# A change to a kernel

A Trainium2 kernel in raw Bass. Each change is traced through the code before it is run; then its result is given, and at the end why.

## The inputs

From the reference program:

~~~python
kernel_name = 'mk_xattn_ffn_d1_seqx_r4_1ec210'
~~~

The reference program's inputs, by name, type and shape:

~~~text
x: float32 [4, 512, 512]
ctx_512: float32 [4, 1601, 128]
L0_xattn_Wq: float32 [2048, 512]
L0_xattn_w_kc_q: float32 [16, 128, 384]
L0_xattn_w_kc_kv: float32 [16, 128, 128]
L0_xattn_W_qr: float32 [16, 384, 64]
L0_xattn_W_kr: float32 [16, 128, 64]
L0_xattn_Wo: float32 [512, 2048]
L0_ffn_router_w: float32 [512, 8]
L0_ffn_router_b: float32 [8]
L0_ffn_expert_w: float32 [8, 512, 512]
L0_ffn_expert_b: float32 [8, 512]
L0_ffn_proj_w: float32 [512, 512]
L0_ffn_proj_b: float32 [512]
L0_ffn_norm_w: float32 [512]
~~~

## The kernel

This version passes the check below. Parts that the changes do not touch are left out, as marked.

~~~python
from contextlib import ExitStack
import numpy as np
import concourse.bass as bass
from concourse import mybir
F32 = mybir.dt.float32
F32R = mybir.dt.float32r
U32 = mybir.dt.uint32
ACT = mybir.ActivationFunctionType
ALU = mybir.AluOpType
AX = mybir.AxisListType
P = 128
B, S, D = 4, 512, 512
L, C = 1601, 128
H, K, CQ, R = 16, 128, 384, 64
# ... lines 15 to 17 left out
ST = S // P
KD = D // P
QT = CQ // P
CH = 402
CHUNKS = [(c * CH, min(CH, L + 1 - c * CH), min(CH, L - c * CH)) for c in range(4)]
GROUPS = [range(4 * g, min(4 * g + 4, LT)) for g in range(4)]
HW = S // 2
NT = B * ST
LN_EPS, RMS_EPS = 1e-5, 1e-6
# ... lines 27 to 55 stand in the diff
        x1_dram = nc.dram_tensor("x1_scratch", (P, NT, D), F32).ap()
        fold_o = nc.dram_tensor("wo_scratch", (H, P, D), F32).ap()
        x1_stored = sem("x1_stored")
# ... lines 59 to 67 left out
        for e in range(E):
            expert_inputs.append((early["eb"][:, e, :], everyone(expert_b[e])))
        expert_inputs = [(place, src, experts_in) for place, src in expert_inputs]
# ... lines 71 to 84 stand in the diff
    over = lambda stack, name, shape: stack.enter_context(nc.sbuf_tensor(name, shape, F32))
    with ExitStack() as shared:
        kv_in = over(shared, "kv_in", [P, LT, C])
# ... lines 88 to 92 left out
    wq = (wq_hi, sb("wq_lo", [P, D], F32R))
# ... lines 94 to 96 left out
    wk_in = sb("wk_in", [P, C])
    qk = pair("qk", [P, S])
# ... lines 99 to 106 left out
    with ExitStack() as shared:
        straight = over(shared, "straight", [P, QT, S])
    qr = (qr_hi, sb("qr_lo", [P, QT, S], F32R))
# ... lines 110 to 120 stand in the diff
    wo_in = sb("wo_in", [P, D])
    ident = sb("ident", [P, P])
    mx = sb("mx", [P, 4])
# ... lines 124 to 130 left out
    psum = lambda name, shape: mem.enter_context(nc.psum_tensor(name, shape, F32))
    score_bank = psum("score_bank", [P, 4, 512])
    turn_bank = [psum(f"turn_bank{i}", [P, 4, P]) for i in (0, 1)]
    ctx_bank = psum("ctx_bank", [P, S])
    item_bank = psum("item_bank", [P, 512])
    tables_in, kv_loaded, x_in = sem("tables_in"), sem("kv_loaded"), sem("x_in")
    rotary_in = sem("rotary_in")
    x1_loaded, wk_loaded, fold_loaded = sem("x1_loaded"), sem("wk_loaded"), sem("fold_loaded")
# ... lines 139 to 144 stand in the diff
        sem("eps_added"), sem("std_ready"), sem("rstd_ready"), sem("xn_ready"))
    kv_mult, kv_roped, kv_hi, kv_lo = sem("kv_mult"), sem("kv_roped"), sem("kv_hi"), sem("kv_lo")
    pro_turned, pro_hi, pro_lo = sem("pro_turned"), sem("pro_hi"), sem("pro_lo")
    wq_hi, wq_lo, wo_hi, wo_lo = sem("wq_hi"), sem("wq_lo"), sem("wo_hi"), sem("wo_lo")
    wr_hi, wr_lo = sem("wr_hi"), sem("wr_lo")
    scores_ready, max_part, nmax_ready = sem("scores_ready"), sem("max_part"), sem("nmax_ready")
    exp_done, sum_done, recip_done = sem("exp_done"), sem("sum_done"), sem("recip_done")
    e_turned, e_hi, e_lo = sem("e_turned"), sem("e_hi"), sem("e_lo")
    pv_done, ctx_hi, ctx_lo = sem("pv_done"), sem("ctx_hi"), sem("ctx_lo")
    qa_ready, qa_hi, qa_lo = sem("qa_ready"), sem("qa_hi"), sem("qa_lo")
    qb_ready, rope_mult, rope_sum = sem("qb_ready"), sem("rope_mult"), sem("rope_sum")
    rope_hi, rope_lo = sem("rope_hi"), sem("rope_lo")
    qc_ready, qc_hi, qc_lo = sem("qc_ready"), sem("qc_hi"), sem("qc_lo")
    op_ready, op_done = sem("op_ready"), sem("op_done")
    f32 = lambda ap: ap.bitcast(F32)
    with nc.Block() as block:
        @block.sync
        def _(sp):
# ... lines 163 to 180 left out
            def load_rotary(h, before):
                if before is not None:
                    sp.wait_ge(wr_lo, before)
                sp.dma_start(wr_in[:], one(w_first, h)[:, D:WK]).then_inc(wr_loaded, 16)
# ... lines 185 to 191 stand in the diff
            def load_fold(h):
                if not (isinstance(h, int) and h == 0):
                    sp.wait_ge(made_o, h)
                sp.dma_start(fold_in[:], one(w_fold, h)).then_inc(fold_loaded, 16)
# ... lines 196 to 206 stand in the diff
                            store_o(h - 1)
                            load_fold(h)
                    else:
                        load_out(h, n0 + h)
                    if has(2):
# ... lines 212 to 217 stand in the diff
                if first:
                    load_fold(0)
                load_keys(1, before(1))
                load_query(1, before(1))
                load_rotary(1, before(1))
                load_keys(2, before(2))
                load_residual(b, first)
# ... lines 225 to 238 stand in the diff
            sp.dma_start(cos_q[:], rope_q[0]).then_inc(tables_in, 16)
            sp.dma_start(sin_q[:], rope_q[1]).then_inc(tables_in, 16)
# ... lines 241 to 245 left out
        def _(pool):
# ... lines 247 to 250 left out
            def low(out, full, high):
                return nc.gpsimd.tensor_tensor(out, full, f32(high), ALU.subtract)
            def first_low(n):
                pool.wait_ge(wq_hi, n + 1)
                low(wq[1][:], wq_in[:], wq[0][:]).then_inc(wq_lo, 1)
# ... lines 256 to 258 left out
            def keys_low(n, p):
                pool.wait_ge(wk_hi, n + 1)
                low(wk[p][1][:], wk_in[:], wk[p][0][:]).then_inc(wk_lo, 1)
# ... lines 262 to 264 left out
            def rope_low(n, m):
                pool.wait_ge(rope_hi, n * 3 + (m + 1))
                low(qr[1][:, m, :], straight[:, m, :], qr[0][:, m, :]).then_inc(rope_lo, 1)
            def head(at):
# ... lines 269 to 279 stand in the diff
                    rope_low(n + 1, 0)
                    rope_low(n + 1, 1)
# ... lines 282 to 288 stand in the diff
                rotary_low(n0)
                keys_low(n0, 0)
# ... lines 291 to 297 left out
        def _(pe):
# ... lines 299 to 302 left out
            def keys(n, p, c, bank):
                if c == 0:
                    pe.wait_ge(wk_lo, n + 1)
                lo, width, _ = CHUNKS[c]
                split_product(bank[:, 0:width], [w[:] for w in wk[p]], [k[:, lo:lo + width] for k in kvT],
                              True, True).then_inc(kr_ready, 1)
            def keys_between(at, i):
# ... lines 310 to 323 stand in the diff
                    w = [t[:, k * P:(k + 1) * P] for t in wq]
                    mm = split_product(item_bank[:], w, [t[:, k, :] for t in xnT], k == 0, k == KD - 1)
                mm.then_inc(qa_ready, 1)
            def chain_b(n, m):
# ... lines 328 to 334 left out
            def chain_c(n):
# ... lines 336 to 341 left out
                mm.then_inc(qc_ready, 1)
            def scores(at, t, c):
# ... lines 344 to 351 stand in the diff
                k = kr[at.two][at.p][:, lo:lo + width]
                nc.tensor.matmul(score_bank[:, c, 0:width], q[0], k, start=True, stop=False)
                nc.tensor.matmul(score_bank[:, c, 0:width], q[1], k, start=False, stop=True).then_inc(scores_ready, 1)
            def turn(n, h, t, g, added=None):
# ... lines 356 to 366 left out
            def fold_output(n):
                pe.wait_ge(fold_loaded, n * 16 + 16)
                pe.wait_ge(e_lo, n * 16 + 16)
                nc.tensor.matmul(turn_bank[1][:].rearrange("p k c -> p (k c)"), fold_in[:, 0:C], fold_in[:, C:C + D],
                                 start=True, stop=True).then_inc(made_o, 1)
            def context(n, half, part, first=False):
                out = ctx_bank[:, half * HW:(half + 1) * HW]
                if part == 0:
                    pe.wait_ge(e_lo, n * 16 + (8 * half + 8))
                    if not first:
                        pe.wait_ge(ctx_lo, n * 2 + half)
                kp, ep = ((0, 0), (0, 1), (1, 0))[part]
                for lt in range(LT):
                    rows = min(P, L - lt * P)
                    mm = nc.tensor.matmul(out, kvl[kp][0:rows, lt, :], eT[half][ep][0:rows, lt, :],
                                          start=(part == 0 and lt == 0), stop=(part == 2 and lt == LT - 1))
                if part == 2:
                    mm.then_inc(pv_done, 1)
            def project(at, j):
# ... lines 386 to 398 left out
            def outputs_before(n, t, bank, any_before):
                before, heads = (t - 1, 1) if t > 0 else (ST - 1, 2)
                those = [j for j in range(ST) if OUT_STAGE[j] == before and j % 2 == bank]
# ... lines 402 to 456 stand in the diff
                elif not first:
# ... lines 458 to 495 left out
        def _(act):
            def hi(out, in_):
                return nc.scalar.activation(out, in_, ACT.Copy)
            def chain_hi(n, m):
                act.wait_ge(rope_sum, n * 3 + (m + 1))
                hi(qr[0][:, m, :], straight[:, m, :]).then_inc(rope_hi, 1)
            def turn_hi(n, h, t, g):
                act.wait_ge(e_turned, n * 16 + (4 * t + g + 1))
                half, k = t // 2, len(GROUPS[g])
                rows = P if g < 3 else LR
                if g == 0 and t % 2 == 0 and h != 0:
                    act.wait_ge(pv_done, n * 2 + (half - 1))
                hi(eT[half][0][0:rows, 4 * g:4 * g + k, (t % 2) * P:(t % 2 + 1) * P], turn_bank[g % 2][0:rows, 0:k, :]).then_inc(e_hi, 1)
            def query_weights_hi(n, first=False):
                act.wait_ge(wq_loaded, n * 16 + 16)
                if not first:
                    act.wait_ge(qa_ready, n)
                hi(wq[0][:], wq_in[:]).then_inc(wq_hi, 1)
# ... lines 514 to 525 stand in the diff
                    act.wait_ge(qc_ready, n)
                hi(wr[0][:], wr_in[:]).then_inc(wr_hi, 1)
            def context_hi(n, half):
                act.wait_ge(pv_done, n * 2 + (half + 1))
                cols = slice(half * HW, (half + 1) * HW)
# ... lines 531 to 561 stand in the diff
                        for c, (lo, _, width) in enumerate(CHUNKS):
# ... lines 563 to 583 stand in the diff
            def inputs_hi(b, g):
# ... lines 585 to 587 left out
                else:
                    lo = GROUPS[g - 4][0] * P
                    width = min(len(GROUPS[g - 4]) * P, LK - lo)
                    hi(kvT[0][:, lo:lo + width], turn_bank[g % 2][:].rearrange("p k c -> p (k c)")[:, 0:width]).then_inc(pro_hi, 1)
            def batch(b, first, last):
# ... lines 593 to 611 left out
                inputs_hi(b, 6)
# ... lines 613 to 625 stand in the diff
            batches(act, batch)
            act.wait_ge(op_done, B * H * 4)
            act.dma_start(x1_dram[:, B * ST - ST:B * ST, :], x1[:]).then_inc(x1_stored, 16)
        @block.vector
        def _(dve):
            def low(out, full, high):
                return nc.vector.tensor_tensor(out, full, f32(high), ALU.subtract)
            def chain_rope(n, m, first=False):
# ... lines 634 to 642 left out
            def turn_lo(n, t, g):
                dve.wait_ge(e_hi, n * 16 + (4 * t + g + 1))
                half, k = t // 2, len(GROUPS[g])
                rows = P if g < 3 else LR
                cols = slice((t % 2) * P, (t % 2 + 1) * P)
                low(eT[half][1][0:rows, 4 * g:4 * g + k, cols], turn_bank[g % 2][0:rows, 0:k, :],
                    eT[half][0][0:rows, 4 * g:4 * g + k, cols]).then_inc(e_lo, 1)
            def reciprocal(n, p):
                dve.wait_ge(exp_done, n * 16 + 16)
# ... lines 652 to 664 stand in the diff
                    dve.wait_ge(wo_lo, n)
                    dve.wait_ge(o_stored, n * 16)
                nc.vector.tensor_copy(wo_in[:], turn_bank[1][:].rearrange("p k c -> p (k c)")).then_inc(copied_o, 1)
            def context_lo(n, half):
                dve.wait_ge(ctx_hi, n * 2 + (half + 1))
                cols = slice(half * HW, (half + 1) * HW)
                low(ctxT[1][:, cols], ctx_bank[:, cols], ctxT[0][:, cols]).then_inc(ctx_lo, 1)
            def add_output(n, p, j, first):
# ... lines 673 to 711 left out
            def rope_keys_sums(b):
                dve.wait_ge(kv_mult, b * 3 + 3)
                nc.vector.tensor_tensor(kv_r[:, :, 0:hc], kv_r[:, :, 0:hc], kv_t[:, :, 0:hc], ALU.subtract).then_inc(kv_roped, 1)
# ... lines 715 to 775 stand in the diff
                dve.wait_ge(pro_hi, b * 8 + (g + 1))
                if g < 4:
                    low(xnT[1][:, :, g * P:(g + 1) * P], turn_bank[g % 2][:], xnT[0][:, :, g * P:(g + 1) * P]).then_inc(pro_lo, 1)
                else:
                    lo = GROUPS[g - 4][0] * P
                    width = min(len(GROUPS[g - 4]) * P, LK - lo)
# ... lines 782 to 786 left out
            def batch(b, first, last):
# ... lines 788 to 803 left out
                inputs_low(b, 6)
# ... lines 805 to 818 stand in the diff
            dve.wait_ge(ident_ready, 1)
            pad_keys()
# ... lines 821 to 825 left out
def experts(nc, mem, sem, x1_dram, x1_stored, early, ew_lo, experts_in, weights_in, proj_w, norm_w, out):
    sb = lambda name, shape, dt=F32: mem.enter_context(nc.sbuf_tensor(name, shape, dt))
    pair = lambda name, shape: (sb(name + "_hi", shape, F32R), sb(name + "_lo", shape, F32R))
# ... lines 829 to 853 left out
    psum = lambda name, shape: mem.enter_context(nc.psum_tensor(name, shape, F32))
# ... lines 855 to 913 left out
            def turn(bank, src, done):
                for k in range(KD):
                    mm = nc.tensor.transpose(bank[:, k, :], src[:, k * P:(k + 1) * P], ident[:])
                mm.then_inc(done, 1)
# ... lines 918 to 960 left out
            def hi(out_ap, in_):
                return nc.scalar.activation(out_ap, in_, ACT.Copy)
# ... lines 963 to 1010 left out
            def low(out_ap, full, high):
                return nc.vector.tensor_tensor(out_ap, full, f32(high), ALU.subtract)
# ... lines 1013 to 1032 left out
                def step(i, ins):
                    ins.then_inc(s["route_step"], 1)
                    dve.wait_ge(s["route_step"], n * 10 + (i + 1))
# ... lines 1036 to 1046 left out
                def step(i, ins):
                    ins.then_inc(s["route_step"], 1)
                    dve.wait_ge(s["route_step"], n * 10 + (i + 1))
# ... lines 1050 to 1126 left out
    return np.repeat(np.sin(f), 2, axis=-1), np.repeat(np.cos(f), 2, axis=-1)
def _layout(inputs):
    a = {k: np.asarray(v) for k, v in inputs.items()}
    order = np.r_[0:128, 192:320, 128:192, 320:384]
    wq = a["L0_xattn_Wq"].reshape(H, K, KD, P).transpose(0, 3, 2, 1).reshape(H, P, D)
    twice = lambda w: np.concatenate([w, w], axis=-1)
# ... lines 1133 to 1140 stand in the diff
    pack = lambda t: t.T.reshape(QT, P, S).transpose(1, 0, 2)
    partner = np.r_[192:320, 0:128, 320:384, 128:192]
    sign = np.r_[np.ones(128), -np.ones(128), np.ones(64), -np.ones(64)].astype(np.float32)
    rope_q = np.stack([pack(cos[:, order]), pack(sin[:, partner] * sign)])
    sin, cos = _rope(L, C)
    pad = lambda t: np.concatenate([t, np.zeros((LT * P - L, C // 2), np.float32)]).reshape(LT, P, C // 2).transpose(1, 0, 2)
    rope_k = np.stack([pad(cos[:, ::2]), pad(sin[:, ::2])], axis=1)
    ew = a["L0_ffn_expert_w"].reshape(E, KD, P, D).transpose(0, 2, 1, 3)
# ... lines 1149 to 1155 stand in the diff
def kernel(**inputs):
    import concourse.bacc as _bacc
# ... lines 1158 to 1165 left out
~~~

## The check

Each version is built for the chip and then run in the instruction-level simulator with its race detector on. The run must end, and the outputs must be finite and agree with the reference within bounds. A version can fail by a data race, a semaphore race, a deadlock, NaN or inf, wrong values, a read of memory that it has not written, or a refusal by the build. The simulator fills memory that was never written with NaN and refuses most reads of bytes that still belong to an earlier tile. The race detector takes semaphore waits and drains, with what follows from them, as order. Queue order serves between TensorE's matmuls and transposes, except in the row-tile case below; on another engine it does not order a compute instruction's write after an earlier compute instruction's read, whatever the distance. It also counts as data races, when nothing orders them, two engines on one PSUM bank and 32-partition quadrant, reads included; two matmuls from different row tiles of one tiling mode into one bank and quadrant; and two Pool instructions in which different Q7 cores both read or both write the same 16 partitions, the cores being counted from each operand's start partition. A wait on an engine's compute instruction covers its earlier compute instructions. Most reads of SBUF or PSUM bytes last written under another tensor's name are refused, padding included.

## Change 1, to the kernel above

~~~diff
--- before.py
+++ after.py
@@ -27,29 +27,28 @@
 WK = D + 2 * CQ
 LK = L + 1
 OUT_STAGE = (2, 2, 3, 3)
-KEYS_AT = [(0, 1), (3, 1)]
 EARLY = {"ew": [P, E * KD, D], "eb": [P, E, D], "pb": [P, D], "x_norm": [P, D],
          "rw_in": [P, KD, E], "rb": [P, E], "lane": [P, E]}
 class Place:
-    def __init__(self, h, n, p, two, fold, b=None, next_batch=None):
-        self.h, self.n, self.p, self.two, self.fold, self.b, self.next_batch = h, n, p, two, fold, b, next_batch
+    def __init__(self, h, n, b, made, p, two, fold, next_batch=None):
+        self.h, self.n, self.b, self.made, self.p, self.two, self.fold, self.next_batch = h, n, b, made, p, two, fold, next_batch
     def has(self, d):
         return self.h is None or 0 <= self.h + d < H
 def heads_of(eng, b, step, first=True, last=True):
     n0 = b * H
     for h in (0, 1):
-        step(Place(h, n0 + h, h % 2, 0, first, b=b))
+        step(Place(h, n0 + h, b, b * 28 + 2 * h, h % 2, 0, first))
     with eng.Fori(0, (H - 4) // 4) as i:
         for h in range(2, 6):
-            step(Place(None, n0 + i * 4 + h, h % 2, h // 2 % 2, first))
+            step(Place(None, n0 + i * 4 + h, b, b * 28 + i * 8 + 2 * h, h % 2, h // 2 % 2, first))
     for h in range(H - 2, H + 1):
-        step(Place(h, n0 + h, h % 2, h // 2 % 2, first, next_batch=None if last else b + 1))
+        step(Place(h, n0 + h, b, b * 28 + 2 * h, h % 2, h // 2 % 2, first, next_batch=None if last else b + 1))
 def batches(eng, step):
     step(0, True, False)
     with eng.Fori(1, B - 1) as b:
         step(b, False, False)
     step(B - 1, False, True)
-def build(nc, x, kv, w_first, w_fold, router_w, router_b, expert_w, expert_b, proj_w,
+def build(nc, x, kv, w_first, w_keys, w_fold, router_w, router_b, expert_w, expert_b, proj_w,
           proj_b, norm_w, rope_q, rope_k, iota, out):
     with ExitStack() as ctx:
         sem = lambda name: ctx.enter_context(nc.semaphore(name))
@@ -71,14 +70,14 @@
         for e in range(E):
             expert_inputs.append((early["ew"][:, e * KD:(e + 1) * KD, :], expert_w[e], weights_in[e]))
         with ExitStack() as mem:
-            attention(nc, mem, sem, x, kv, w_first, w_fold, fold_o, rope_q, rope_k, x1_dram, x1_stored,
+            attention(nc, mem, sem, x, kv, w_first, w_keys, w_fold, fold_o, rope_q, rope_k, x1_dram, x1_stored,
                       expert_inputs)
         with ExitStack() as mem:
             kept = [mem.enter_context(nc.sbuf_tensor("kept_" + name, shape, F32R if name == "ew" else F32))
                     for name, shape in EARLY.items()]
             experts(nc, mem, sem, x1_dram, x1_stored, early, kept[0], experts_in, weights_in, proj_w,
                     everyone(norm_w), out)
-def attention(nc, mem, sem, x, kv, w_first, w_fold, fold_o, rope_q, rope_k, x1_dram, x1_stored,
+def attention(nc, mem, sem, x, kv, w_first, w_keys, w_fold, fold_o, rope_q, rope_k, x1_dram, x1_stored,
               expert_inputs):
     sb = lambda name, shape, dt=F32: mem.enter_context(nc.sbuf_tensor(name, shape, dt))
     pair = lambda name, shape: (sb(name + "_hi", shape, F32R), sb(name + "_lo", shape, F32R))
@@ -110,11 +109,14 @@
     turned_q = sb("turned_q", [P, QT, S])
     kvT = pair("kvT", [P, LK])
     fold_in = sb("fold_in", [P, C + D])
-    xn = [sb(f"xn{p}", [P, D]) for p in (0, 1)]
+    with ExitStack() as shared:
+        xn = [over(shared, f"xn{p}", [P, D]) for p in (0, 1)]
+    qc0 = pair("qc0", [P, S])
+    new_keys = pair("new_keys", [P, CH])
     kvl = pair("kvl", [P, LT, C])
     kr = [[sb(f"kr{two}_{p}", [P, LK], F32R) for p in (0, 1)] for two in (0, 1)]
     wo = pair("wo", [P, D])
-    qc = [pair(f"qc{p}", [P, S]) for p in (0, 1)]
+    qc = [qc0, pair("qc1", [P, S])]
     ctxT = pair("ctxT", [P, S])
     e32 = sb("e32", [P, LK])
     x1 = sb("x1", [P, ST, D])
@@ -139,6 +141,8 @@
     made_o, copied_o, o_stored = sem("made_o"), sem("copied_o"), sem("o_stored")
     wk_hi, wk_lo = sem("wk_hi"), sem("wk_lo")
     kr_ready, kr_hi, kr_lo = sem("kr_ready"), sem("kr_hi"), sem("kr_lo")
+    first_kr_hi, first_kr_lo = sem("first_kr_hi"), sem("first_kr_lo")
+    a_placed, b_placed = sem("a_placed"), sem("b_placed")
     wq_loaded, wr_loaded, wo_loaded = sem("wq_loaded"), sem("wr_loaded"), sem("wo_loaded")
     ident_zero, ident_ready, pad_ready = sem("ident_zero"), sem("ident_ready"), sem("pad_ready")
     stat_made, var_ready, eps_added, std_ready, rstd_ready, xn_ready = (sem("stat_made"), sem("var_ready"),
@@ -185,7 +189,7 @@
             def load_keys(h, before):
                 if before is not None:
                     sp.wait_ge(wk_lo, before)
-                sp.dma_start(wk_in[:], one(w_first, h)[:, WK:WK + C]).then_inc(wk_loaded, 16)
+                sp.dma_start(wk_in[:], one(w_keys, h)).then_inc(wk_loaded, 16)
             def load_out(h, before):
                 sp.wait_ge(wo_lo, before)
                 sp.dma_start(wo_in[:], one(fold_o, h)).then_inc(wo_loaded, 16)
@@ -196,11 +200,21 @@
             def store_o(h):
                 sp.wait_ge(copied_o, h + 1)
                 sp.dma_start(one(fold_o, h), wo_in[:]).then_inc(o_stored, 16)
+            def place_keys(n, two, p, i):
+                lo, width, _ = CHUNKS[2 * p + i]
+                a, b = (f32(t[:, lo:lo + width]) for t in kr[two])
+                high, low = (f32(t[:, 0:width]) for t in new_keys)
+                sp.wait_ge(kr_lo, n * 2 + (i + 5))
+                sp.dma_start(a[0:R], high[0:R]).then_inc(a_placed, 16)
+                sp.dma_start(a[R:P], low[0:R]).then_inc(a_placed, 16)
+                sp.dma_start(b[R:P], high[R:P]).then_inc(b_placed, 16)
+                sp.dma_start(b[0:R], low[R:P]).then_inc(b_placed, 16)
             def load_weights(b, first, last):
                 n0 = b * H
                 before = lambda h: None if first and isinstance(h, int) and h == 0 else n0 + h
-                def place(h, has):
+                def place(h, two, p, has):
                     if has(2):
+                        place_keys(n0 + h, 1 - two, p, 0)
                         load_query(h + 2, before(h + 2))
                     if first:
                         if has(-1):
@@ -212,6 +226,8 @@
                         load_rotary(h + 2, before(h + 2))
                     if has(3):
                         load_keys(h + 3, before(h + 3))
+                    if has(2):
+                        place_keys(n0 + h, 1 - two, p, 1)
                 load_query(0, before(0))
                 load_rotary(0, before(0))
                 load_keys(0, before(0))
@@ -225,14 +241,15 @@
                 if not first:
                     sp.wait_ge(o_stored, H * 16)
                 at = lambda h: lambda d: 0 <= h + d < H
-                place(0, at(0))
-                with sp.Fori(1, H - 3) as h:
-                    place(h, lambda d: True)
+                place(0, 0, 0, at(0))
+                with sp.Fori(1, H - 6, 4) as h:
+                    for k in range(1, 5):
+                        place(h + (k - 1), k // 2 % 2, k % 2, lambda d: True)
                 for h in range(H - 3, H - 1):
-                    place(h, at(h))
+                    place(h, h // 2 % 2, h % 2, at(h))
                 if not last:
                     load_inputs(b + 1, False)
-                place(H - 1, at(H - 1))
+                place(H - 1, 1, 1, at(H - 1))
                 if first:
                     store_o(H - 1)
             load_inputs(0, True)
@@ -269,11 +286,11 @@
                 n = at.n
                 if at.has(1):
                     rotary_low(n + 1)
+                if at.has(2):
+                    keys_low(n + 2, at.p)
                 if at.has(-1):
                     pool.wait_ge(wo_hi, n)
                     low(wo[1][:], wo_in[:], wo[0][:]).then_inc(wo_lo, 1)
-                if at.has(2):
-                    first_low(n + 2)
                 if at.has(1):
                     rope(n + 1, 0)
                     rope(n + 1, 1)
@@ -282,7 +299,7 @@
                     rope(n + 1, 2)
                     rope_low(n + 1, 2)
                 if at.has(2):
-                    keys_low(n + 2, at.p)
+                    first_low(n + 2)
             def batch(b, first, last):
                 n0 = b * H
                 first_low(n0)
@@ -310,14 +327,13 @@
                 n = at.n + 1
                 if i == 0:
                     pe.wait_ge(wk_lo, n + 1)
-                    pe.wait_ge(qc_lo, n)
                 else:
                     pe.wait_ge(rope_mult, n * 3 + 3)
                 lo, width, _ = CHUNKS[2 * at.p + i]
                 split_product(item_bank[:, 0:width], [w[:] for w in wk[1 - at.p]],
                               [k[:, lo:lo + width] for k in kvT], True, True).then_inc(kr_ready, 1)
             def keys_taken(at, i):
-                pe.wait_ge(kr_lo, (at.n + 2 - at.p) * 4 + (4 * at.p + 2 * i + 2))
+                pe.wait_ge(kr_lo, at.n * 2 + (i + 5))
             def chain_a(n):
                 pe.wait_ge(wq_lo, n + 1)
                 for k in range(KD):
@@ -344,8 +360,11 @@
                 lo, width, _ = CHUNKS[c]
                 if t == 0 and c == 0:
                     pe.wait_ge(qc_lo, at.n + 1)
-                    if at.p == 0:
-                        pe.wait_ge(kr_lo, at.n * 4 + 8)
+                    if at.h == 0:
+                        pe.wait_ge(kr_lo, at.n * 2 + 4)
+                    elif at.p == 0:
+                        pe.wait_ge(a_placed, at.made * 32)
+                        pe.wait_ge(b_placed, at.made * 32)
                 if t > 0 or at.h != 0:
                     pe.wait_ge(exp_done, at.n * 16 + (4 * t + c - 3))
                 q = [w[:, t * P:(t + 1) * P] for w in qc[at.p]]
@@ -402,55 +421,88 @@
                 return n * 4 + (those[-1] + 1 - heads * 4) if those and any_before else None
             def head(at):
                 n = at.n
-                for t in range(ST):
-                    for c in range(4):
-                        if at.has(0):
-                            scores(at, t, c)
-                        if t == 1 and c == 1 and at.fold and at.has(0) and at.has(-1):
-                            pe.wait_ge(copied_o, n)
-                        if t > 0 and at.has(0):
-                            turn(n, at.h, t - 1, c, outputs_before(n, t, c, at.has(-1)))
-                        if t == 0 and at.has(-1):
-                            turn(n - 1, None, ST - 1, c, outputs_before(n, 0, c, at.has(-2)))
-                        if at.has(2) and (t, c) in KEYS_AT:
-                            keys_between(at, KEYS_AT.index((t, c)))
-                    if t == 0:
-                        if at.has(-1):
-                            context(n - 1, 0, 2)
-                            if at.fold:
-                                fold_output(n - 1)
-                        if at.has(1):
-                            if at.has(2):
-                                keys_taken(at, 0)
-                            chain_a(n + 1)
-                    if t == 1:
-                        if at.has(1):
-                            chain_b(n + 1, 0)
-                        if at.has(-1):
-                            context(n - 1, 1, 0)
-                            context(n - 1, 1, 1)
-                        if at.has(1):
-                            chain_b(n + 1, 1)
-                        if at.has(-1):
-                            context(n - 1, 1, 2)
-                    if t == 2:
-                        if at.has(1):
-                            chain_b(n + 1, 2)
-                        if at.has(-1):
-                            project(at, 0)
-                            project(at, 1)
-                        if at.has(0):
-                            context(n, 0, 0, at.h == 0)
-                    if t == 3:
-                        if at.has(1):
-                            if at.has(2):
-                                keys_taken(at, 1)
-                            chain_c(n + 1)
-                        if at.has(-1):
-                            project(at, 2)
-                            project(at, 3)
-                        if at.has(0):
-                            context(n, 0, 1)
+                here, before, after, later = at.has(0), at.has(-1), at.has(1), at.has(2)
+                def score(t, c):
+                    if here:
+                        scores(at, t, c)
+                def turned(t, g):
+                    if here:
+                        turn(n, at.h, t, g, outputs_before(n, t + 1, g, before))
+                def turned_before(g):
+                    if before:
+                        turn(n - 1, None, ST - 1, g, outputs_before(n, 0, g, at.has(-2)))
+                score(0, 0)
+                if later:
+                    keys_between(at, 0)
+                score(0, 1)
+                turned_before(0)
+                turned_before(1)
+                score(0, 2)
+                if before:
+                    context(n - 1, 0, 2)
+                score(0, 3)
+                turned_before(2)
+                turned_before(3)
+                if after:
+                    if later:
+                        keys_taken(at, 0)
+                    chain_a(n + 1)
+                if before and at.fold:
+                    fold_output(n - 1)
+                score(1, 0)
+                score(1, 1)
+                turned(0, 0)
+                if at.fold and here and before:
+                    pe.wait_ge(copied_o, n)
+                turned(0, 1)
+                score(1, 2)
+                score(1, 3)
+                if before:
+                    context(n - 1, 1, 0, at.h == 1)
+                turned(0, 2)
+                turned(0, 3)
+                if after:
+                    chain_b(n + 1, 0)
+                if before:
+                    context(n - 1, 1, 1)
+                score(2, 0)
+                turned(1, 0)
+                score(2, 1)
+                if after:
+                    chain_b(n + 1, 1)
+                score(2, 2)
+                turned(1, 1)
+                turned(1, 2)
+                score(2, 3)
+                if before:
+                    context(n - 1, 1, 2)
+                turned(1, 3)
+                if after:
+                    chain_b(n + 1, 2)
+                if before:
+                    project(at, 0)
+                    project(at, 1)
+                if here:
+                    context(n, 0, 0, at.h == 0)
+                score(3, 0)
+                if later:
+                    keys_between(at, 1)
+                score(3, 1)
+                turned(2, 0)
+                turned(2, 1)
+                score(3, 2)
+                if here:
+                    context(n, 0, 1)
+                turned(2, 2)
+                turned(2, 3)
+                score(3, 3)
+                if after:
+                    if later:
+                        keys_taken(at, 1)
+                    chain_c(n + 1)
+                if before:
+                    project(at, 2)
+                    project(at, 3)
             def turn_inputs(b, first, g):
                 if g >= 2:
                     pe.wait_ge(pro_lo, b * 8 + (g - 1))
@@ -514,12 +566,20 @@
             def key_weights_hi(n, p):
                 act.wait_ge(wk_loaded, n * 16 + 16)
                 hi(wk[p][0][:], wk_in[:]).then_inc(wk_hi, 1)
-            def keys_hi(n, two, c, bank):
+            def first_keys_hi(n, two, c, bank):
                 act.wait_ge(kr_ready, n * 2 + (c + 1))
                 lo, width, _ = CHUNKS[c]
                 for p in (0, 1):
                     own = slice(p * R, (p + 1) * R)
-                    hi(kr[two][p][own, lo:lo + width], bank[own, 0:width]).then_inc(kr_hi, 1)
+                    hi(kr[two][p][own, lo:lo + width], bank[own, 0:width]).then_inc((first_kr_hi, kr_hi)[p], 1)
+            def keys_hi(at, i):
+                n = at.n
+                act.wait_ge(kr_ready, n * 2 + (i + 5))
+                if not (at.h == 0 and at.fold and i == 0):
+                    act.wait_ge(a_placed, at.made * 32 + i * 32)
+                    act.wait_ge(b_placed, at.made * 32 + i * 32)
+                width = CHUNKS[2 * at.p + i][1]
+                hi(new_keys[0][:, 0:width], item_bank[:, 0:width]).then_inc(kr_hi, 1)
             def rotary_weights_hi(n, first=False):
                 act.wait_ge(wr_loaded, n * 16 + 16)
                 if not first:
@@ -531,31 +591,15 @@
                 hi(ctxT[0][:, cols], ctx_bank[:, cols]).then_inc(ctx_hi, 1)
             def head(at):
                 n = at.n
-                for t in range(ST):
-                    if t == 2 and at.has(-1):
-                        context_hi(n - 1, 1)
-                    for g in range(4):
-                        if t > 0 and at.has(0):
-                            turn_hi(n, at.h, t - 1, g)
-                        if t == 0 and at.has(-1):
-                            turn_hi(n - 1, None, ST - 1, g)
-                        if t == 3 and g == 1 and at.has(1):
-                            chain_hi(n + 1, 2)
-                        if t == 0 and g == 1 and at.has(1):
-                            rotary_weights_hi(n + 1)
-                        if at.has(2) and (t, g) in KEYS_AT:
-                            keys_hi(n + (2 - at.p), 1 - at.two, 2 * at.p + KEYS_AT.index((t, g)), item_bank)
-                    if t == 2 and at.has(1):
-                        chain_hi(n + 1, 0)
-                        chain_hi(n + 1, 1)
-                    if t == 0 and at.has(-1):
-                        context_hi(n - 1, 0)
-                    if t == 0 and at.h == H and at.next_batch is not None:
-                        norm_root(at.next_batch)
-                    if t == 3 and at.has(1):
-                        act.wait_ge(qc_ready, n + 2)
-                        hi(qc[1 - at.p][0][:], item_bank[:]).then_inc(qc_hi, 1)
-                    if at.has(0):
+                here, before, after, later = at.has(0), at.has(-1), at.has(1), at.has(2)
+                def turned(t, g):
+                    if here:
+                        turn_hi(n, at.h, t, g)
+                def turned_before(g):
+                    if before:
+                        turn_hi(n - 1, None, ST - 1, g)
+                def exps(t):
+                    if here:
                         act.wait_ge(nmax_ready, n * 4 + (t + 1))
                         if not (isinstance(n, int) and n == 0 and t == 0):
                             act.wait_ge(e_turned, n * 16 + 4 * t)
@@ -563,21 +607,61 @@
                             nc.scalar.activation(e32[:, lo:lo + width], score_bank[:, c, 0:width], ACT.Exp,
                                                  bias=nmax[:, at.p, t:t + 1],
                                                  accum_out=sums[:, at.p, t, c:c + 1]).then_inc(exp_done, 1)
-                    if t == 0 and at.has(1):
-                        act.wait_ge(qa_ready, n + 2)
-                        hi(qk[0][:], item_bank[:]).then_inc(qa_hi, 1)
-                    if t == 1 and at.has(-1):
-                        if at.fold:
-                            act.wait_ge(copied_o, n)
-                        else:
-                            act.wait_ge(wo_loaded, n * 16 - 16 * H)
-                        if at.has(-2):
-                            act.wait_ge(op_ready, n * 4 - 4)
-                        hi(wo[0][:], wo_in[:]).then_inc(wo_hi, 1)
-                    if t == 1 and at.has(2):
-                        query_weights_hi(n + 2)
-                    if t == 2 and at.has(2):
-                        key_weights_hi(n + 2, at.p)
+                if later:
+                    keys_hi(at, 0)
+                turned_before(0)
+                turned_before(1)
+                if before:
+                    context_hi(n - 1, 0)
+                turned_before(2)
+                turned_before(3)
+                if at.h == H and at.next_batch is not None:
+                    norm_root(at.next_batch)
+                exps(0)
+                if after:
+                    act.wait_ge(qa_ready, n + 2)
+                    hi(qk[0][:], item_bank[:]).then_inc(qa_hi, 1)
+                if after:
+                    rotary_weights_hi(n + 1)
+                turned(0, 0)
+                turned(0, 1)
+                if before:
+                    if at.fold:
+                        act.wait_ge(copied_o, n)
+                    else:
+                        act.wait_ge(wo_loaded, n * 16 - 16 * H)
+                    if at.has(-2):
+                        act.wait_ge(op_ready, n * 4 - 4)
+                    hi(wo[0][:], wo_in[:]).then_inc(wo_hi, 1)
+                turned(0, 2)
+                if later:
+                    key_weights_hi(n + 2, at.p)
+                turned(0, 3)
+                exps(1)
+                turned(1, 0)
+                turned(1, 1)
+                turned(1, 2)
+                if later:
+                    query_weights_hi(n + 2)
+                if before:
+                    context_hi(n - 1, 1)
+                turned(1, 3)
+                if after:
+                    chain_hi(n + 1, 0)
+                    chain_hi(n + 1, 1)
+                exps(2)
+                if after:
+                    chain_hi(n + 1, 2)
+                turned(2, 0)
+                turned(2, 1)
+                if later:
+                    keys_hi(at, 1)
+                turned(2, 2)
+                turned(2, 3)
+                if after:
+                    act.wait_ge(qc_ready, n + 2)
+                    hi(qc[1 - at.p][0][:], item_bank[:]).then_inc(qc_hi, 1)
+                exps(3)
             def norm_root(b):
                 act.wait_ge(eps_added, b + 1)
                 nc.scalar.activation(std[:], var[:], ACT.Sqrt).then_inc(std_ready, 1)
@@ -613,13 +697,13 @@
                 chain_hi(n0, 0)
                 chain_hi(n0, 1)
                 for c in range(3):
-                    keys_hi(n0, 0, c, score_bank[:, c])
+                    first_keys_hi(n0, 0, c, score_bank[:, c])
                 inputs_hi(b, 7)
                 chain_hi(n0, 2)
                 hi(kvl[0][:], kv_r[:]).then_inc(kv_hi, 1)
                 act.wait_ge(qc_ready, n0 + 1)
                 hi(qc[0][0][:], item_bank[:]).then_inc(qc_hi, 1)
-                keys_hi(n0, 0, 3, score_bank[:, 3])
+                first_keys_hi(n0, 0, 3, score_bank[:, 3])
                 act.wait_ge(kv_lo, b + 1)
                 heads_of(act, b, head, first, last)
             norm_root(0)
@@ -652,13 +736,20 @@
                 nc.vector.tensor_reduce(rsum[:], sums[:, p], AX.X, ALU.add).then_inc(sum_done, 1)
                 dve.wait_ge(sum_done, n + 1)
                 nc.vector.reciprocal(recip[:, p], rsum[:]).then_inc(recip_done, 1)
-            def keys_lo(n, two, c, bank):
+            def first_keys_lo(n, b, two, c, bank):
                 lo, width, _ = CHUNKS[c]
                 for p in (0, 1):
                     own, other = slice(p * R, (p + 1) * R), slice((1 - p) * R, (2 - p) * R)
-                    dve.wait_ge(kr_hi, n * 4 + (2 * c + p + 1))
+                    if p == 0:
+                        dve.wait_ge(first_kr_hi, b * 4 + (c + 1))
+                    else:
+                        dve.wait_ge(kr_hi, n * 2 + (c + 1))
                     low(kr[two][p][other, lo:lo + width], bank[own, 0:width],
-                        kr[two][p][own, lo:lo + width]).then_inc(kr_lo, 1)
+                        kr[two][p][own, lo:lo + width]).then_inc((first_kr_lo, kr_lo)[p], 1)
+            def keys_lo(at, i):
+                dve.wait_ge(kr_hi, at.n * 2 + (i + 5))
+                width = CHUNKS[2 * at.p + i][1]
+                low(new_keys[1][:, 0:width], item_bank[:, 0:width], new_keys[0][:, 0:width]).then_inc(kr_lo, 1)
             def copy_o(n):
                 dve.wait_ge(made_o, n + 1)
                 if not (isinstance(n, int) and n == 0):
@@ -715,61 +806,98 @@
                 nc.vector.tensor_tensor(kv_r[:, :, hc:C], kv_r[:, :, hc:C], kv_t[:, :, hc:C], ALU.add).then_inc(kv_roped, 1)
             def head(at):
                 n = at.n
-                for t in range(ST):
-                    if t == 2 and at.has(-1):
-                        context_lo(n - 1, 1)
-                    for c, (_, _, width) in enumerate(CHUNKS):
-                        if at.has(0):
-                            dve.wait_ge(scores_ready, n * 16 + (4 * t + c + 1))
-                            nc.vector.tensor_reduce(mx[:, c:c + 1], score_bank[:, c, 0:width], AX.X, ALU.max).then_inc(max_part, 1)
-                        if t > 0 and at.has(0):
-                            turn_lo(n, t - 1, c)
-                        if t == 0 and at.has(-1):
-                            turn_lo(n - 1, ST - 1, c)
-                        if at.has(2) and (t, c) in KEYS_AT:
-                            keys_lo(n + (2 - at.p), 1 - at.two, 2 * at.p + KEYS_AT.index((t, c)), item_bank)
-                    if at.has(0):
+                here, before, after, later = at.has(0), at.has(-1), at.has(1), at.has(2)
+                def maximum(t, c):
+                    if here:
+                        dve.wait_ge(scores_ready, n * 16 + (4 * t + c + 1))
+                        nc.vector.tensor_reduce(mx[:, c:c + 1], score_bank[:, c, 0:CHUNKS[c][2]], AX.X, ALU.max).then_inc(max_part, 1)
+                def shift(t):
+                    if here:
                         dve.wait_ge(max_part, n * 16 + (4 * t + 4))
                         nc.vector.tensor_reduce(nmax[:, at.p, t:t + 1], mx[:], AX.X, ALU.max, negate=True).then_inc(nmax_ready, 1)
-                    if t == 1 and at.has(-1):
-                        reciprocal(n - 1, 1 - at.p)
-                    if t == 0:
-                        if at.has(-1):
-                            context_lo(n - 1, 0)
-                            if at.fold:
-                                copy_o(n - 1)
-                        if at.has(1):
-                            dve.wait_ge(qa_hi, n + 2)
-                            low(qk[1][:], item_bank[:], qk[0][:]).then_inc(qa_lo, 1)
-                    if t == 1:
-                        if at.has(1):
-                            chain_rope(n + 1, 0)
-                        if at.has(1):
-                            chain_rope(n + 1, 1)
-                    if t == 2:
-                        if at.has(1):
-                            chain_rope(n + 1, 2)
-                        if at.has(-1):
-                            if at.h == 1:
-                                dve.wait_ge(x1_loaded, at.b * 16 + 16)
-                            add_output(n - 1, 1 - at.p, 0, at.h == 1)
-                            add_output(n - 1, 1 - at.p, 1, at.h == 1)
-                    if t == 0 and at.h == H and at.next_batch is not None:
-                        norm(at.next_batch, 0)
-                        norm(at.next_batch, 1)
-                        rope_keys_products(at.next_batch, False)
-                    if t == 3:
-                        if at.has(1):
-                            dve.wait_ge(qc_hi, n + 2)
-                            low(qc[1 - at.p][1][:], item_bank[:], qc[1 - at.p][0][:]).then_inc(qc_lo, 1)
-                        if at.has(-1):
-                            add_output(n - 1, 1 - at.p, 2, at.h == 1)
-                            add_output(n - 1, 1 - at.p, 3, at.h == 1)
-                    if t == 0 and at.h == H - 1 and at.next_batch is not None:
-                        dve.wait_ge(qa_ready, n + 1)
-                        pad_keys()
-                    if t == 3 and at.h == H - 1 and at.next_batch is not None:
-                        norm_stats(at.next_batch)
+                def turned(t, g):
+                    if here:
+                        turn_lo(n, t, g)
+                def turned_before(g):
+                    if before:
+                        turn_lo(n - 1, ST - 1, g)
+                maximum(0, 0)
+                if later:
+                    keys_lo(at, 0)
+                turned_before(0)
+                turned_before(1)
+                maximum(0, 1)
+                maximum(0, 2)
+                maximum(0, 3)
+                shift(0)
+                turned_before(2)
+                if before:
+                    context_lo(n - 1, 0)
+                turned_before(3)
+                if at.h == H - 1 and at.next_batch is not None:
+                    dve.wait_ge(qa_ready, n + 1)
+                    pad_keys()
+                if at.h == H and at.next_batch is not None:
+                    norm(at.next_batch, 0)
+                    norm(at.next_batch, 1)
+                    rope_keys_products(at.next_batch, False)
+                if before and at.fold:
+                    copy_o(n - 1)
+                maximum(1, 0)
+                maximum(1, 1)
+                if after:
+                    dve.wait_ge(qa_hi, n + 2)
+                    low(qk[1][:], item_bank[:], qk[0][:]).then_inc(qa_lo, 1)
+                maximum(1, 2)
+                turned(0, 0)
+                turned(0, 1)
+                maximum(1, 3)
+                if before:
+                    reciprocal(n - 1, 1 - at.p)
+                shift(1)
+                turned(0, 2)
+                turned(0, 3)
+                if after:
+                    chain_rope(n + 1, 0)
+                maximum(2, 0)
+                maximum(2, 1)
+                turned(1, 0)
+                if after:
+                    chain_rope(n + 1, 1)
+                turned(1, 1)
+                maximum(2, 2)
+                turned(1, 2)
+                maximum(2, 3)
+                turned(1, 3)
+                if before:
+                    context_lo(n - 1, 1)
+                shift(2)
+                if after:
+                    chain_rope(n + 1, 2)
+                if before:
+                    if at.h == 1:
+                        dve.wait_ge(x1_loaded, at.b * 16 + 16)
+                    add_output(n - 1, 1 - at.p, 0, at.h == 1)
+                    add_output(n - 1, 1 - at.p, 1, at.h == 1)
+                maximum(3, 0)
+                turned(2, 0)
+                turned(2, 1)
+                if later:
+                    keys_lo(at, 1)
+                maximum(3, 1)
+                maximum(3, 2)
+                maximum(3, 3)
+                turned(2, 2)
+                turned(2, 3)
+                shift(3)
+                if after:
+                    dve.wait_ge(qc_hi, n + 2)
+                    low(qc[1 - at.p][1][:], item_bank[:], qc[1 - at.p][0][:]).then_inc(qc_lo, 1)
+                if before:
+                    add_output(n - 1, 1 - at.p, 2, at.h == 1)
+                    add_output(n - 1, 1 - at.p, 3, at.h == 1)
+                if at.h == H - 1 and at.next_batch is not None:
+                    norm_stats(at.next_batch)
             def pad_keys():
                 nc.vector.tensor_tensor(kv_in[:, LT - 1, :], ident[:], ident[:], ALU.subtract).then_inc(pad_ready, 1)
             def inputs_low(b, g):
@@ -805,14 +933,14 @@
                 chain_rope(n0, 2, True)
                 first_rope(n0, 2)
                 for c in range(3):
-                    keys_lo(n0, 0, c, score_bank[:, c])
+                    first_keys_lo(n0, b, 0, c, score_bank[:, c])
                 inputs_low(b, 7)
                 dve.wait_ge(rope_hi, n0 * 3 + 3)
                 dve.wait_ge(rope_lo, n0 * 3 + 2)
                 low(qr[1][:, 2, :], straight[:, 2, :], qr[0][:, 2, :]).then_inc(rope_lo, 1)
                 dve.wait_ge(qc_hi, n0 + 1)
                 low(qc[0][1][:], item_bank[:], qc[0][0][:]).then_inc(qc_lo, 1)
-                keys_lo(n0, 0, 3, score_bank[:, 3])
+                first_keys_lo(n0, b, 0, 3, score_bank[:, 3])
                 dve.wait_ge(kv_hi, b + 1)
                 low(kvl[1][:], kv_r[:], kvl[0][:]).then_inc(kv_lo, 1)
                 heads_of(dve, b, head, first, last)
@@ -1133,8 +1261,8 @@
     qr = twice(a["L0_xattn_W_qr"][:, order, :]).reshape(H, QT, P, 2 * R).transpose(0, 2, 1, 3).reshape(H, P, CQ)
     kr = a["L0_xattn_W_kr"]
     of = np.r_[0, np.arange(1, H) + np.arange(1, H) % 2, 0][:H] % H
-    a_pair = np.concatenate([kr[of], kr[of + 1]], axis=2)
-    w_first = np.concatenate([wq, a["L0_xattn_w_kc_q"][:, :, order], qr, a_pair], axis=2)
+    w_keys = np.concatenate([kr[of], kr[of + 1]], axis=2)
+    w_first = np.concatenate([wq, a["L0_xattn_w_kc_q"][:, :, order], qr], axis=2)
     wo = a["L0_xattn_Wo"].reshape(D, H, K).transpose(1, 2, 0)
     w_fold = np.concatenate([a["L0_xattn_w_kc_kv"], wo], axis=2)
     sin, cos = _rope(S, CQ)
@@ -1149,7 +1277,7 @@
     pw = a["L0_ffn_proj_w"].reshape(KD, P, D).transpose(1, 0, 2)
     rw = a["L0_ffn_router_w"].reshape(KD, P, E).transpose(1, 0, 2)
     iota = np.broadcast_to(np.arange(E, dtype=np.float32), (P, E))
-    return {"x": a["x"], "kv": a["ctx_512"], "w_first": w_first, "w_fold": w_fold,
+    return {"x": a["x"], "kv": a["ctx_512"], "w_first": w_first, "w_keys": w_keys, "w_fold": w_fold,
             "router_w": rw, "router_b": a["L0_ffn_router_b"], "expert_w": ew, "expert_b": a["L0_ffn_expert_b"],
             "proj_w": pw, "proj_b": a["L0_ffn_proj_b"], "norm_w": a["L0_ffn_norm_w"],
             "rope_q": rope_q.astype(np.float32), "rope_k": rope_k.astype(np.float32), "iota": iota}
~~~

### Trace

1. Hunks in order.
- `Place` gains `made`; `KEYS_AT` goes.
- `w_keys` becomes its own DRAM input, split from `w_first`.
- `xn` moves into a `shared` stack; `qc0` and `new_keys` follow it.
- New semaphores: `first_kr_hi/lo`, `a_placed`, `b_placed`.
- SP gains `place_keys`; its head loop is unrolled by 4.
- Pool swaps `keys_low` and `first_low`.
- PE has new waits in `keys_between`, `keys_taken` and `scores`, and a rewritten `head`.
- ACT and DVE: `keys_hi/lo` go to `new_keys`, `first_keys_*` serve the prologue, heads rewritten.
- `_layout` splits the weights.

2. Counts. Per batch `kr_ready` gets 4 from the prologue and 2 from each of heads 0..13, so 32 = 2H. `kr_hi` and `kr_lo` now get only the p=1 increments of `first_keys_*` (4) plus 28, again 32. Head h waits for `n * 2 + (i + 5)`: h=0 gives 5 and 6, h=13 gives 31 and 32, and batch 1 h=0 gives 37. `first_kr_hi` counts 4 per batch, matching `b * 4 + (c + 1)`. All agree.

3. `a_placed` receives 32 per placement, 28 placements per batch. Head 2 waits for made=4, 128: heads 0 and 1 have placed chunks 0..3. Head 6 in the loop (i=1, h=2): 8+4=12, also 2·6. Head 14: 28. Batch 1 head 0: 28. Can a later DMA's early increments meet a wait? The Trainium skill's DMA page warns that two DMAs in flight on one semaphore can do that. Here placement (n,i) is issued after `kr_lo`, which follows `keys_hi`, which waited for every earlier placement on both semaphores. At each wait no more than the awaited total has been issued, so the full total is the only way to meet it.

4. `new_keys` reuse. ACT overwrites `new_keys[0]` after both placed counts; DVE's low half waits on `kr_hi`, hence behind the same. The only skip is batch 0, h=0, i=0, the first write. Widths 402, 402, 402, 396 fit CH. The pieces `a[R:P]` from `low[0:R]` and `b[0:R]` from `low[R:P]` reproduce the former own/other layout. Both DMA sides are viewed as F32, so no casting DMA arises on SP.

5. Could placement overwrite `kr[1 - two]` while scores read it? Head n places after `kr_lo`, after its `keys_between` matmul, issued after `score(0, 0)` of head n. The last reader of that buffer, head n-1, is earlier on PE. The scores of an even head wait for both counts; the odd head follows on PE. Closed.

6. SP loop `sp.Fori(1, H - 6, 4)` runs 1, 5, 9, covering heads 1..12, then 13, 14, 15. k=4 gives two=0, p=0, right for heads 4, 8, 12. Head 13 places with two=0, p=1, into `kr[1]`, which head 14 (two=1) reads.

7. `item_bank`. `keys_between` i=0 loses `qc_lo`; `score(0, 0)` just before waits `at.n + 1`, the same value. i=1 keeps `rope_mult`. `chain_a` and `chain_c` follow `keys_taken`, whose DVE increment follows the ACT read.

8. `context(n - 1, 1, 0, at.h == 1)` drops the `ctx_lo` wait at h=1. Can PE write the second half of `ctx_bank` while ACT or DVE reads the first? The remaining wait is `e_lo` at (n-1)·16+16, from `turned_before(3)` on DVE. DVE runs `context_lo(n - 1, 0)` before that, and it waited on `ctx_hi`. The wait covers the earlier DVE instruction, so both reads are over. For other h the named wait stays.

9. Turn banks. `turned(2, 0)` and `turned(2, 1)` pass stage 3 to `outputs_before`, which picks outputs 0 and 1, issued just before. `turned_before(0)` and `(1)` pick 2 and 3 of the previous head. `copied_o` still precedes `turned(0, 1)` in bank 1. `context(n,0,0)` follows the last half-1 matmul, so no group is cleared open.

10. Deadlock, first quarter. DVE reaches `shift(0)` after `maximum(0, 3)`; PE's `score(0, 3)` needs only the previous head's exps and earlier work. `turned_before(2)` on PE needs DVE group 0, done before `maximum(0, 1)`. ACT's `exps(0)` needs `shift(0)` and all four turns. PE's fold precedes `score(1, 0)`; DVE's `copy_o` precedes `maximum(1, 0)`; ACT's `wo_hi` follows. No cycle.

11. Later quarters. PE issues `score(1, 2)` before `turned(0, 2)`, so DVE's `maximum(1, 2)` then `turned(0, 0)` is met. `score(2, 3)` and context part 2 come before `turned(1, 3)`; ACT's `context_hi` needs them and also precedes that turn. DVE wants `maximum(3, 3)` before `turned(2, 2)`; PE's turns (2,2) and (2,3) need only DVE's (2,0) and (2,1), which are earlier. `keys_hi(at, 1)` needs the first placement, issued early by SP. Pool's `keys_low` needs `key_weights_hi` before `turned(0, 3)`; ropes come later. `load_query(h + 2)` needs the preceding head's `first_low`. No cycle among printed lines.

12. Weight reuse: `key_weights_hi(n + 2, p)` overwrites `wk[p]`, last read by head n-1's i=1 product; ACT's `keys_hi` there already waited on its `kr_ready`.

13. `xn` shares bytes with `qc0`: 2×2048 each. `norm(next)` writes `xn` in head 16; the last `qc0` reads are head 14's scores, and DVE has since waited for head 15's scores. In the prologue `qc0` is written after `qc_ready`, behind the `xn` transposes on PE. Each name is rewritten before being read. Space falls by 4096 and rises by 3216.

14. Do early expert loads overlay `qc0` or `new_keys`? Their waits are left out. If they follow `chain_c(15)`, PE has by then run head 14's scores, which waited for every placement. Nothing printed shows a violation.

15. `mx` reuse: `maximum(1, 0)` waits on scores that waited on exps, which waited on `nmax_ready`. `norm` now precedes `copy_o` in head 16, but the root on ACT precedes everything that needs that copy.

16. Forecast: a pass. The riskiest new access is the DMA write into `kr`, closed by `pe.wait_ge(a_placed, at.made * 32)` and its `b_placed` twin; the remaining doubt is the unseen expert-load waits over the relocated `qc0`.

Verdict before the run: it passes the check (chance of passing: 77 in 100).

### Result

The version passed the check. It also gave the right result on a Trainium2 chip.

## Why change 1 passed

A near version failed with a data race:

~~~text
PsumBankConflict: PSUM bank conflict (core 0): PE WRITE(ctx_bank) and the earlier Activation READ(ctx_bank) both use PSUM bank 6, partitions 0-31, and nothing orders them: the earlier instruction is Activation instruction #93 and engine PE is only synchronized with Activation instructions through #92.
Prior Instruction I-9978 : ACT Activation wait:S[pv_done]>=2 out=[dt.float32r@ctxT_hi_set+256:[[512, 128], [1, 256]]] in=[dt.float32@ctx_bank_set+256:[[512, 128], [1, 256]], 0, 1, 0] func=ActivationFunctionType.Copy  update:S[ctx_hi]++1
[cut]
~~~

From that version to this one (the hunks that bear on the fault; 17 others are left out):

~~~diff
--- before.py
+++ after.py
@@ -393,5 +394,5 @@
                     pe.wait_ge(e_lo, n * 16 + (8 * half + 8))
                     if not first:
-                        pe.wait_ge(ctx_lo, n * 2 + (half - 1))
+                        pe.wait_ge(ctx_lo, n * 2 + half)
                 kp, ep = ((0, 0), (0, 1), (1, 0))[part]
                 for lt in range(LT):
@@ -636,18 +634,25 @@
                         act.wait_ge(op_ready, n * 4 - 4)
                     hi(wo[0][:], wo_in[:]).then_inc(wo_hi, 1)
-                for g in range(1, 4):
-                    turned(1, g)
-                if before:
-                    context_hi(n - 1, 1)
+                turned(0, 2)
+                if later:
+                    key_weights_hi(n + 2, at.p)
+                turned(0, 3)
+                exps(1)
+                turned(1, 0)
+                turned(1, 1)
+                turned(1, 2)
                 if later:
                     query_weights_hi(n + 2)
+                if before:
+                    context_hi(n - 1, 1)
+                turned(1, 3)
                 if after:
                     chain_hi(n + 1, 0)
                     chain_hi(n + 1, 1)
                 exps(2)
+                if after:
+                    chain_hi(n + 1, 2)
                 turned(2, 0)
                 turned(2, 1)
-                if after:
-                    chain_hi(n + 1, 2)
                 if later:
                     keys_hi(at, 1)
@@ -861,8 +866,10 @@
                     chain_rope(n + 1, 1)
                 turned(1, 1)
+                maximum(2, 2)
                 turned(1, 2)
-                maximum(2, 2)
                 maximum(2, 3)
                 turned(1, 3)
+                if before:
+                    context_lo(n - 1, 1)
                 shift(2)
                 if after:
@@ -875,14 +882,12 @@
                 maximum(3, 0)
                 turned(2, 0)
-                if before:
-                    context_lo(n - 1, 1)
                 turned(2, 1)
                 if later:
                     keys_lo(at, 1)
                 maximum(3, 1)
+                maximum(3, 2)
+                maximum(3, 3)
                 turned(2, 2)
                 turned(2, 3)
-                maximum(3, 2)
-                maximum(3, 3)
                 shift(3)
                 if after:
~~~

The easiest place to break was `ctx_bank`: one PSUM bank holds both halves, so a matmul into half 0 must wait until ACT and DVE have read half 1.

`context(n, 0, 0, at.h == 0)` waits on `pe.wait_ge(ctx_lo, n * 2 + half)`. For n=1 that is 2, the increment of `context_lo(0, 1)`, which itself waited for `ctx_hi` at 2. Both reads are therefore over.

The near version had `n * 2 + (half - 1)`, so PE waited only for 1. The message's reader waits `S[pv_done]>=2` and reads at `ctx_bank_set+256`: it is `context_hi(0, 1)`. The writer is likely `context(1, 0, 0)`. That version placed the ACT read after `turned(1, 3)`, so PE's other wait, `e_lo` at 24, covered ACT only through the turn before it, likely the message's #92. Here `context_hi(n - 1, 1)` stands before `turned(1, 3)`, so the `e_lo` chain covers the ACT read too. DVE's `context_lo(n - 1, 1)` follows `turned(1, 3)` and needs the `ctx_lo` wait.

For half 1 at h=1, where that wait is skipped, `e_lo` covers `context_lo(n - 1, 0)`, since DVE runs it before `turned_before(3)`.

The deciding rule, two engines on one bank and quadrant whatever the columns, is stated in the check, in the message and by the Trainium skill's PSUM page.

The trace in hindsight. Step 8 looked at the right bank but covered only half 1; the near version's hazard, half 0 written during half 1's read, was not examined. Step 9 treated that write only as a cleared group, and step 16 ranked the `kr` DMA first.

False:
- Step 1, "PE has new waits in `keys_between`": it only loses `qc_lo`, as step 7 says.
- Step 5, "The last reader of that buffer, head n-1": for odd heads it is n-2 (head 3 fills `kr[0]`, last read by head 1). "The scores of an even head wait for both counts": head 0 waits on `kr_lo` instead.
- Step 12, "last read by head n-1's i=1 product": for head 0 it is the prologue.

Steps 10 and 11 (the body of `turn`), 13 (transposes) and 14 (expert loads) rested on left-out lines; the pass settles those doubts for the check, and the chip result was right.

To carry over. When reads and writes of two halves of one PSUM bank are reordered, check for each half's first matmul that its waits cover both engines' reads of the other half, and recount the semaphore value.
